# A change to a kernel

A Trainium2 kernel in raw Bass for eight cores. Each change is traced through the code before it is run; then its result is given, and at the end why.

## The inputs

From the reference program:

~~~python
kernel_name = 'mk_adj_preln_d1_adj_r2_325dd4'
~~~

The reference program's inputs, by name, type and shape, before any split over the cores:

~~~text
x: float32 [128, 120, 512]
adj: float32 [120, 120]
L0_gnn_W1: float32 [512, 128]
L0_gnn_b1: float32 [128]
L0_gnn_W2: float32 [128, 512]
L0_gnn_b2: float32 [512]
L0_gnn_g_w: float32 [128, 120]
L0_gnn_g_b: float32 [128]
L0_gnn_th_w: float32 [128, 120]
L0_gnn_th_b: float32 [128]
L0_gnn_ph_w: float32 [128, 120]
L0_gnn_ph_b: float32 [128]
L0_gnn_wo_w: float32 [120, 128]
L0_gnn_wo_b: float32 [120]
L0_gnn_bn_gamma: float32 [120]
L0_gnn_bn_beta: float32 [120]
L0_gnn_bn_mean: float32 [120]
L0_gnn_bn_var: float32 [120]
~~~

## The kernel

This version passes the check below. Parts that the changes do not touch are left out, as marked.

~~~python
import itertools
from contextlib import ExitStack
import numpy as np
import concourse.bass as bass
from concourse import mybir
from concourse.alu_op_type import AluOpType as ALU
F32, F32R = mybir.dt.float32, mybir.dt.float32r
ACT = mybir.ActivationFunctionType
AX = mybir.AxisListType.X
# ... lines 10 to 15 stand in the diff
STEPS = N - 2
FACTORS = 7
LEAF = 15
LEAF_AT = LEAF + 1
SWEEP_AT = LEAF_AT + 24
SLOTS = 12
SCHEDULE = (("Lk X2", "S", "rS", "A1", "Ln dp", "", "", "c", "cL c2", "Lmax e2", "t3 rE", "dlt"),
            ("", "", "", "", "den", "", "", "rden", "ns", "o", "nf f o2", "thr X1 rc2"))
LATE = ("Lk", "X2")
LATE_FROM = 52
SWEEPS = 48
TRIED_FIRST, TRIED, TRIED_LAST = 10, 16, 8
TRIED_MOST = max(TRIED_FIRST, TRIED, TRIED_LAST)
REFINE, LEAF_REFINE = (1, 3), 2
RUN = 15
RUNS = N // RUN
EPS = 2.0 ** -24
LN_EPS = 1e-5
BN_EPS = 1e-5
def shape_constants():
    p = np.arange(P)[:, None]
    n = np.arange(N)[None, :]
    parts = {
        "ident": p == np.arange(P)[None, :],
        "ones": np.ones((P, P)),
# ... lines 41 to 54 left out
class Chain:
    def __init__(self, engine, sem):
        self.engine, self.sem, self.n = engine, sem, 0
# ... lines 58 to 60 left out
    def wait(self, back=0):
        if self.n > back:
            self.engine.wait_ge(self.sem, self.n - back)
    def link(self, ins):
        self.mark(ins)
        self.wait()
# ... lines 67 to 70 left out
def gnn_block(nc, x, adj, W1, b1, W2, b2, g_w, g_b, th_w, th_b, ph_w, ph_b, wo_w, wo_b,
              bn_gamma, bn_beta, bn_mean, bn_var, consts, out):
    _, at = shape_constants()
    with ExitStack() as ctx:
# ... lines 75 to 78 left out
        def sem(name):
            return ctx.enter_context(nc.semaphore(name))
        bank = [ctx.enter_context(nc.psum_tensor(f"bank{i}", [P, 512], F32)) for i in range(8)]
# ... lines 82 to 84 left out
        ident, ones, above = (const(k) for k in ("ident", "ones", "above"))
        last, index, row_no, frac, spread, tiny = (
            const(k) for k in ("last", "index", "row", "frac", "spread", "tiny"))
        w1_sb = sb("w1_sb", P, DC, HID)
        w2_sb = sb("w2_sb", P, D)
        b2_row = sb("b2_row", 1, D)
        b2_all = sb("b2_all", P, D)
        b1_col = sb("b1_col", P, 1)
        gwb = sb("gwb", P, N1)
        thb = sb("thb", P, N1)
        phb = sb("phb", P, N1)
        wo_sb = sb("wo_sb", P, HID)
        bn = sb("bn", P, 8)
        bnw = sb("bnw", P, 8)
        woS = sb("woS", P, HID)
# ... lines 100 to 102 left out
        id1 = sb("id1", P, N1)
# ... lines 104 to 109 left out
        F = sb("F", P, 3 * (STEPS + 2) + 1)
# ... lines 111 to 167 left out
        PP = sb("PP", P, RUN + 1, 2 * RUNS)
        rP = sb("rP", P, RUN + 1, 2 * RUNS)
# ... lines 170 to 183 left out
        Y = sb("Y", P, BATCH * HID)
        yb = sb("yb", P, 2, HID)
# ... lines 186 to 194 left out
        w2H = sbr("w2H", P, D)
        w2L = sbr("w2L", P, D)
        fw = sb("fw", P, 3, HID)
        fwH = sbr("fwH", P, 3, HID)
        fwL = sbr("fwL", P, 3, HID)
# ... lines 200 to 216 left out
        s_setv = sem("setup_on_dve")
        s_ls = sem("leaf_sign_ready")
        s_bn = sem("batch_norm_ready")
# ... lines 220 to 231 left out
        s_xms = sem("x_factor_ready")
        s_colp = sem("column_half_updated")
        s_col = sem("column_updated")
        s_pg = sem("p_ready")
        s_qg = sem("q_ready")
        s_row = sem("update_rows")
        s_xrow = sem("update_x_rows")
        s_rx = sem("x_rows_copied")
        s_Aq = sem("matrix_half_updated")
        s_A = sem("matrix_updated")
        s_end = sem("first_entry")
        s_T = sem("tridiagonal_row_ready_and_spread")
        s_V = sem("reflectors_ready")
        s_G = sem("reflector_dots")
        s_L = sem("reflector_factor_ready")
        s_pw = sem("power_product")
        s_pc = sem("power_copied")
        s_Q = sem("transform_ready")
        s_lw = sem("leaf_square_ready")
        s_lr = sem("leaf_root_ready")
        s_leaf = sem("leaf_step")
        s_lm = sem("leaf_entry_before_last_ready")
        s_ld = sem("leaf_entries_multiplied")
        s_dp = sem("leaf_mean_ready")
# ... lines 256 to 261 stand in the diff
        s_lp = sem("sweeps_joined_on_dve")
        s_lq = sem("sweeps_joined_on_pe")
        s_tb = sem("leaf_results_turned_and_spread")
        s_lam = sem("largest_eigenvalue_spread")
        s_ind = sem("shifts_compared")
        s_cs = sem("shifts_counted")
        s_xl = [sem("x_loaded_0"), sem("x_loaded_1")]
        s_ysum = sem("row_sum_ready")
        s_ymean = sem("row_mean_ready")
        s_yrelu = sem("relu_ready")
        s_ysq = sem("square_sum_ready")
        s_yrstd = sem("rstd_ready")
        s_ytr = sem("relu_transposed")
        s_yev = sem("relu_transpose_copied")
        s_ymm = sem("first_product")
        s_pool = sem("pool_step")
        s_act = sem("act_step")
        s_fold = sem("folded_weights_ready")
        s_fp = sem("weights_turned_and_copied")
        s_ur = sem("vectors_turned_and_multiplied")
        s_hmm = sem("h_product")
        s_h = sem("h_ready")
        s_yb = sem("first_product_fetched")
        s_omm = sem("out_product")
# ... lines 286 to 320 left out
        def _(sp):
            sp.dma_start(A0[0:N, :], adj).then_inc(s_adj, 16)
            sp.dma_start(C[:, :], consts).then_inc(s_adj, 16)
            for i, v in enumerate((bn_gamma, bn_beta, bn_mean, bn_var, wo_b)):
                sp.dma_start(bn[0:N, i:i + 1], column(v, N)).then_inc(s_w, 16)
            sp.dma_start(b1_col[:, :], column(b1, HID)).then_inc(s_w, 16)
            for t, w, b in ((gwb, g_w, g_b), (thb, th_w, th_b), (phb, ph_w, ph_b)):
                sp.dma_start(t[:, 0:N], w).then_inc(s_w, 16)
                sp.dma_start(t[:, N:N1], column(b, HID)).then_inc(s_w, 16)
            sp.dma_start(wo_sb[0:N, :], wo_w).then_inc(s_w, 16)
            sp.dma_start(w1_sb[:, :, :], W1.rearrange("(c p) h -> p c h", p=P)).then_inc(s_w, 16)
            sp.dma_start(w2_sb[:, :], W2).then_inc(s_w, 16)
            sp.dma_start(b2_row[:, :], b2.rearrange("(o d) -> o d", o=1)).then_inc(s_w, 16)
# ... lines 334 to 342 left out
            for b in range(2, BATCH):
# ... lines 344 to 353 left out
            for b in range(2, BATCH):
                store(b - 2, b % 2)
                load_res(b, b % 2, True)
            for par in range(2):
                store(BATCH - 2 + par, par)
            for par in range(2):
                sp.wait_ge(s_st[par], 16 * (BATCH // 2))
        @block.vector
        def _(dve):
# ... lines 363 to 381 left out
            ch.mark(dve.tensor_copy(unit, ident[0:N, 0:N - 1][:, ::-1]))
            ch.mark(dve.tensor_reduce(col[0:N, 0:1], A, AX, ALU.add))
            ch.link(TT(L1[0:N, :], A, ident[0:N, 0:N], ALU.mult))
            ch.link(dve.tensor_reduce(col[0:N, 1:2], L1[0:N, :], AX, ALU.add))
            ch.link(TT(col[0:N, 2:3], col[0:N, 0:1], col[0:N, 1:2], ALU.subtract))
# ... lines 387 to 389 left out
            TS(L2[0:N, :], ident[0:N, 0:N], col[0:N, 7:8], None, ALU.mult).then_inc(s_setv, 1)
            ch.link(STT(out=L1[0:N, :], in0=ident[0:N, 0:N], scalar=col[0:N, 3:4], in1=A,
# ... lines 392 to 397 left out
            ch.link(TT(LQ[0:N, 0:N], bank[1][0:N, 0:N], LQ[0:N, 0:N], ALU.add))
            A1 = LQ[0:N, 0:N]
            ch.link(STT(out=A1, in0=A1, scalar=0.5, in1=ident[0:N, 0:N], op0=ALU.mult, op1=ALU.subtract))
# ... lines 401 to 602 left out
                pick = by_row(count, n, K)
                ch.mark(STT(out=Q, in0=Q, scalar=-1e25, in1=pick, op0=ALU.max, op1=ALU.mult))
                yield
                ch.mark(STT(out=B, in0=B, scalar=-1e25, in1=pick, op0=ALU.max, op1=ALU.mult))
                yield
                ch.wait(back=1)
                ch.mark(dve.tensor_reduce(dn, Q, AX, ALU.add))
                yield
                ch.wait(back=1)
                ch.mark(dve.tensor_reduce(up, B, AX, ALU.add))
                yield
                ch.mark(TS(al, a, lam, None, ALU.subtract))
                yield
                ch.wait(back=1)
                ch.mark(dve.reciprocal(ev[:, 4, 0:n - 1], dn[:, 0:n - 1]))
                yield
                ch.mark(dve.reciprocal(ev[:, 3, 1:n], up[:, 1:n]))
                yield
            def runs_begin():
                ch.mark(dve.tensor_copy(NE[:, 0, :], nE2[:, 0:N]))
                ch.mark(dve.tensor_copy(NE[:, 1, 1:N], nE2[:, 1:N][:, ::-1]))
                ch.mark(dve.memset(NE[:, 1, 0:1], 0.0))
                ch.mark(dve.memset(ZZ[:, 0:2, :, :], 0.0))
                ch.mark(dve.memset(RR[:, :, 0:1], 1.0))
# ... lines 627 to 633 stand in the diff
                    return t.rearrange("p g (b i) -> p (g b) i", i=RUN)[:, :, i].unsqueeze(2).broadcast_to([P, 2 * RUNS, 2])
                ch.mark(TT(zs_[:, 0, :, :], ZZ[:, 0, :, :], at_(NE, 0), ALU.mult))
                for i in range(RUN):
                    if i == 0:
                        ch.wait(back=1)
                    else:
                        ch.wait()
                    ch.mark(TT(zt[:, :, :], ZZ[:, i + 1, :, :], at_(DD, i), ALU.mult))
                    if i + 1 < RUN:
                        ch.mark(TT(zs_[:, (i + 1) % 2, :, :], ZZ[:, i + 1, :, :], at_(NE, i + 1), ALU.mult))
                    ch.wait(back=1 if i + 1 < RUN else 0)
                    ch.mark(TT(ZZ[:, i + 2, :, :], zt[:, :, :], zs_[:, i % 2, :, :], ALU.add))
                ch.wait()
                ends = ZZ[:, RUN:RUN + 2, :, :].rearrange("p i (g b) v -> p i g b v", g=2)
                ch.mark(dve.reciprocal(rr[:, :], ends[:, 0, :, 0, 0]))
                ch.wait()
                ch.mark(STT(out=RR[:, :, 1], in0=rr[:, :], scalar=1e30, in1=ends[:, 1, :, 0, 0], op0=ALU.min, op1=ALU.mult))
                ch.wait()
                for b in range(1, RUNS - 1):
                    ch.mark(TT(ry[:, 0, :, :], ends[:, :, :, b, 0], RR[:, :, b].unsqueeze(1).broadcast_to([P, 2, 2]), ALU.mult))
                    ch.wait()
                    ch.mark(TT(ry[:, 1, :, :], ry[:, 0, :, :], ends[:, :, :, b, 1], ALU.add))
                    ch.wait()
                    ch.mark(dve.reciprocal(rr[:, :], ry[:, 1, 0, :]))
                    ch.wait()
                    ch.mark(STT(out=RR[:, :, b + 1], in0=rr[:, :], scalar=1e30, in1=ry[:, 1, 1, :], op0=ALU.min, op1=ALU.mult))
                    ch.wait()
# ... lines 661 to 667 stand in the diff
                def run_view(v):
                    return v.rearrange("p (b i) -> p b i", i=RUN)
                up, dn, ru, rd = (ev[:, i, 0:N] for i in range(1, 5))
                for g, q, r in ((0, dn, rd), (1, up[:, ::-1], ru[:, ::-1])):
                    ch.mark(STT(out=run_view(q), in0=side(rP, g, 0), scalar=1e25, in1=side(PP, g, 1), op0=ALU.min, op1=ALU.mult))
                    ch.mark(STT(out=run_view(r), in0=side(rP, g, 1), scalar=1e25, in1=side(PP, g, 0), op0=ALU.min, op1=ALU.mult))
            def twisted(ch, n, e, an, refine, al, ends_too):
                _, up, dn, ru, rd, z = (ev[:, i, 0:n] for i in range(6))
                ch.wait()
                gam, oh2 = ev[:, 6, 0:n], ev[:, 7, 0:n]
                cum = ev[:, 6, 1:n + 1]
                gs, yt, yb, Pd, Pu = (XB[:, i, 0:n] for i in range(5))
                FD, FU = XB[:, 5, 1:n + 1], XB[:, 6, 0:n]
                if ends_too:
                    ch.mark(dve.reciprocal(rd[:, n - 1:n], dn[:, n - 1:n]))
                    yield
                    ch.mark(dve.reciprocal(ru[:, 0:1], up[:, 0:1]))
                    yield
                ch.mark(TT(gam, dn, up, ALU.add))
                yield
                ch.wait()
                ch.mark(TT(gs, gam, al, ALU.subtract))
                yield
                ch.wait()
# ... lines 692 to 901 left out
            def begin_part(k, i):
                if (k, i) >= held[0] and next(begin, None) == "turn":
                    turns.append(k if i < 2 else k + 1)
                    held[0] = turns[-1], SLOTS - 3
# ... lines 906 to 974 left out
                did("S", dve.tensor_reduce(S, L0, AX, ALU.add))
            lc = Chain(dve, s_leaf)
            begin, held = leaf_begin(), [(LEAF_AT, SLOTS // 2)]
# ... lines 978 to 1056 left out
            ch.link(TT(TR[0:1, 1:1 + STEPS], TR[0:1, 1:1 + STEPS], xy[0:1, :], ALU.mult))
# ... lines 1058 to 1061 left out
            TT(V[0:N, :], ident[0:N, 1:N - 1][:, ::-1], V[0:N, :], ALU.subtract).then_inc(s_V, 1)
            dve.wait_ge(s_T, 2)
            ch.link(dve.tensor_copy(T[:, :], bank[3][:, 0:2 * N + 1]))
            VV = bank[2][0:STEPS, 0:STEPS]
            dve.wait_ge(s_G, 1)
            ch.link(TT(VL[0:STEPS, :], VV, ident[0:STEPS, 0:STEPS], ALU.mult))
            ch.link(dve.tensor_reduce(dg[0:STEPS, 0:1], VL[0:STEPS, :], AX, ALU.add))
            ch.link(dve.reciprocal(dg[0:STEPS, 1:2], dg[0:STEPS, 0:1]))
            ch.link(TS(dg[0:STEPS, 2:3], dg[0:STEPS, 1:2], -2.0, None, ALU.mult))
# ... lines 1071 to 1087 left out
            def leaf_signs():
# ... lines 1089 to 1300 left out
                lc.wait()
                lc.mark(TS(fac, fac, -1.0, None, ALU.add))
                yield
                lc.wait()
                lc.mark(TS(fac, fac, nz, 1.0, ALU.mult, ALU.add))
                yield
                lc.wait()
                dve.tensor_tensor(lf[:, 500:501], sgnS, fac, ALU.mult).then_inc(s_ls, 1)
                yield
            beside = itertools.chain(late_sweeps(), leaf_signs())
            for _ in bisect(ch, 2, N, a, e, an, bank[2][:, 0:1]):
                next(beside, None)
            for _ in beside:
                pass
            runs_begin()
            is_low, is_high, centre, quarter, reach_, step_, middle, move, below_ = (bi[:, i:i + 1] for i in range(14, 23))
            ch.mark(TT(is_high, is_high, is_low, ALU.subtract))
            ch.mark(TS(quarter, w, 0.25, None, ALU.mult))
            ch.mark(STT(out=centre, in0=w, scalar=0.5, in1=lo, op0=ALU.mult, op1=ALU.add))
            ch.wait(back=2)
            ch.mark(TS(is_low, is_high, 0.5, None, ALU.mult))
            ch.wait()
            ch.mark(STT(out=lam, in0=is_low, scalar=w, in1=centre, op0=ALU.mult, op1=ALU.add))
            ch.mark(TT(is_high, is_high, is_high, ALU.mult))
# ... lines 1325 to 1331 stand in the diff
            ch.wait()
            ch.mark(TS(negative, ev[:, 2, 0:N], 0.0, None, ALU.is_lt))
            ch.mark(TT(reach_, reach_, reach_, ALU.mult))
            ch.wait(back=1)
            ch.link(dve.tensor_reduce(below_, negative, AX, ALU.add))
            ch.link(TS(below_, below_, row_no, None, ALU.is_le))
            ch.link(TS(below_, below_, -2.0, 1.0, ALU.mult, ALU.add))
            ch.mark(STT(out=middle, in0=below_, scalar=step_, in1=centre, op0=ALU.mult, op1=ALU.add))
            for _ in twisted(ch, N, e, an, REFINE[0], DD[:, 0, :], False):
                pass
            ch.link(TT(move, lam, middle, ALU.subtract))
# ... lines 1343 to 1349 stand in the diff
            dve.wait_ge(s_setv, 5)
            dve.wait_ge(s_ls, 2)
            in_half = {}
            def done(name, ins):
                ch.mark(ins)
                in_half[name] = ch.n
            def need(*names):
                dve.wait_ge(s_v, max(in_half[name] for name in names))
            ch.wait()
            done("gaps", TS(dAB, dAB, lam, None, ALU.subtract))
            done("masses", dve.tensor_reduce(sgn[:, 0:8], al.rearrange("p (c i) -> p c i", i=LEAF), AX, ALU.add))
            done("ends_A", TT(zAB[:, 0, :], ec[:, 0:7, LEAF - 1], zc[:, 0:7, LEAF - 2], ALU.mult))
            need("gaps")
            done("rgaps", dve.reciprocal(dAB, dAB))
            done("ends_B", TT(zAB[:, 1, :], eN[:, 1:8, 0], zc[:, 1:8, 1], ALU.mult))
            need("masses")
            done("mass", dve.tensor_tensor_scan(sgn[:, 8:16], sgn[:, 0:8], sgn[:, 0:8], 0.0, ALU.add, ALU.bypass))
            done("turned", TT(cz, cz, zc[:, 1:8, 0], ALU.mult))
            need("rgaps", "ends_B")
            done("ends", TT(zAB, zAB, dAB, ALU.mult))
            need("mass")
            done("inA", TS(ia[:, 0, :], sgn[:, 8:15], half, None, ALU.is_gt))
            need("turned")
            done("sum", TT(cz, cz, zc[:, 0:7, LEAF - 1], ALU.add))
# ... lines 1374 to 1421 left out
            TS(dgs[0:N, :], ident[0:N, 0:N], t0[0:N], None, ALU.mult).then_inc(s_setv, 1)
            dve.wait_ge(s_ur, 4)
            STT(out=uiT[0:N, :], in0=bank[2][0:N, 0:N], scalar=t0[0:N], in1=ident[0:N, 0:N], op0=ALU.mult,
# ... lines 1425 to 1428 left out
            ch.mark(dve.tensor_copy(fw[0:N1, 2, 0:N], bank[5][0:N1, 0:N]))
            ch.mark(dve.tensor_copy(woU[:, :], bank[5][:, 128:128 + N]))
            ch.wait(back=1)
            ch.mark(upper(fwH[0:N1, 2, 0:N], fw[0:N1, 2, 0:N]))
            ch.wait()
            lower(fwL[0:N1, 2, 0:N], fw[0:N1, 2, 0:N], fwH[0:N1, 2, 0:N]).then_inc(s_fold, 1)
            def keep_out(b, par):
# ... lines 1436 to 1438 left out
                TT(outA[0:N, :], bank[1][0:N, :], b2_all[0:N, :], ALU.add).then_inc(s_o, 1)
# ... lines 1440 to 1442 left out
                upper(outH[0:N1, par, :], outA[0:N1, :]).then_inc(s_oh, 1)
# ... lines 1444 to 1446 left out
            def lower_psi_g(b, par):
                dve.wait_ge(s_ps, b + 1)
                lower(psiL[0:N1, par, :], bank[2][0:N1, 0:HALF], psiH[0:N1, par, :]).then_inc(s_psl, 1)
# ... lines 1450 to 1499 left out
            for b in range(1, BATCH - 1):
                turn(b, b % 2)
            turn(BATCH - 1, 1, more=False)
            sums(BATCH - 1, 1)
            lower_probs(BATCH - 1, 1)
            residual(BATCH - 1, 1)
        @block.scalar
        def _(act):
            RX = bank[6], bank[1]
            def p_term(k):
# ... lines 1510 to 1513 left out
                act.activation(RPS[0:n, k % 2, 0:n], bank[0][0:n, 0:n], ACT.Copy,
                               scale=F[0:n, 3 * k + 3:3 * k + 4]).then_inc(s_rx, 1)
            def x_term(k):
# ... lines 1517 to 1519 left out
                act.activation(RXS[0:n, k % 2, 0:n], RX[k % 2][0:n, 0:n], ACT.Copy,
                               scale=qg[0:n, k:k + 1]).then_inc(s_rx, 1)
# ... lines 1522 to 1524 left out
            def leaf_sign(s):
                act.wait_ge(s_leaf, t3_done[s])
                act.activation(sd, t3, ACT.Sign, bias=tiny[0:1])
            def leaf_root(s):
                act.wait_ge(s_lw, s + 1)
                act.activation(root, dlt, ACT.Sqrt, scale=dlt, bias=e2).then_inc(s_lr, 1)
            def leaf_entries(s):
                act.wait_ge(s_lb, 2 * s + 1)
                act.activation(d_m, dlt, ACT.Identity, scale=2.0, bias=d_l).then_inc(s_lm, 1)
                act.activation(e2s, e2, ACT.Copy, scale=EPS ** -2)
                act.wait_ge(s_lm, s + 1)
                act.activation(dd, d_m, ACT.Abs, scale=d_l).then_inc(s_ld, 1)
            for k in range(STEPS):
                act.wait_ge(s_dx, k + 1)
                act.activation(sq[0:N - 1 - k, k:k + 1], bank[3][0:N - 1 - k, 3:4], ACT.Sqrt,
                               scale=4.0).then_inc(s_sq, 1)
# ... lines 1541 to 1555 left out
            act.activation(VT[0:STEPS, :], bank[6][0:STEPS, 0:N][:, ::-1], ACT.Copy)
            act.activation(WT[0:STEPS, :], bank[6][0:STEPS, 0:N], ACT.Copy).then_inc(s_pc, 1)
            act.wait_ge(s_pw, 2)
            act.activation(PT[0:STEPS, 0, :], bank[2][0:STEPS, 128:128 + STEPS], ACT.Copy).then_inc(s_pc, 1)
            for j in range(FACTORS):
                act.wait_ge(s_pw, j + 3)
                if j < FACTORS - 1:
                    act.activation(WT[0:STEPS, :], bank[6][0:STEPS, 0:N], ACT.Copy)
                    act.activation(PW[0:STEPS, 1 - j % 2, :], bank[2][0:STEPS, 0:STEPS], ACT.Copy)
                    act.activation(PT[0:STEPS, 1 - j % 2, :], bank[2][0:STEPS, 128:128 + STEPS],
                                   ACT.Copy).then_inc(s_pc, 1)
                else:
                    act.activation(WT[0:STEPS, :], bank[6][0:STEPS, 0:N][:, ::-1], ACT.Copy,
                                   scale=dg[0:STEPS, 2:3]).then_inc(s_pc, 1)
            act.wait_ge(s_pw, FACTORS + 3)
            act.activation(QT[0:N, :], bank[5][0:N, 0:N], ACT.Copy).then_inc(s_Q, 1)
# ... lines 1572 to 1575 left out
            def row_sum(b, par):
# ... lines 1577 to 1579 left out
                act.activation(scr[0:N, :], xin[0:N, par, :], ACT.Copy,
                               accum_out=st[0:N, par, 0:1]).then_inc(s_ysum, 1)
            def relu_squares(b, par):
# ... lines 1583 to 1585 left out
                act.activation(rl[0:N, par, :], xin[0:N, par, :], ACT.Relu,
                               bias=st[0:N, par, 1:2]).then_inc(s_yrelu, 1)
                act.wait_ge(s_ysum, b + 1)
                if b >= 2:
                    act.wait_ge(s_pool, b + POOL0 - 1)
                act.activation(scr[0:N, :], xin[0:N, par, :], ACT.Square, bias=st[0:N, par, 1:2],
                               accum_out=st[0:N, par, 2:3]).then_inc(s_ysq, 1)
            def keep_relu_t(b, par):
                act.wait_ge(s_ytr, b + 1)
                if b >= 2:
                    act.wait_ge(s_ymm, b - 1)
                act.activation(rlT[:, par, :, :], bank[7][:, 0:DC * N].rearrange("p (c n) -> p c n", c=DC),
                               ACT.Copy).then_inc(s_yev, 1)
            def keep_first(b, par):
                act.wait_ge(s_ymm, b + 1)
                act.wait_ge(s_yrstd, b + 1)
                act.activation(Y[0:N, b * HID:(b + 1) * HID], bank[1][0:N, 0:HID], ACT.Copy,
                               scale=st[0:N, par, 5:6]).then_inc(s_act, 1)
            def ln_turn(k, par):
                if 0 <= k < BATCH:
                    keep_first(k, par)
                if k + 3 < BATCH:
                    row_sum(k + 3, 1 - par)
                if -2 <= k < BATCH - 2:
# ... lines 1610 to 1627 stand in the diff
            act.activation(Yt[0:N, :], bank[1][0:N, 0:N], ACT.Copy).then_inc(s_ur, 1)
            act.wait_ge(s_ur, 3)
            act.activation(UR[0:N, :], bank[2][0:N, 0:N], ACT.Copy).then_inc(s_ur, 1)
            def stage1(b, par):
                act.wait_ge(s_hmm, b + 1)
                if b >= 2:
                    act.wait_ge(s_omm, b - 1)
                act.activation(hTH[:, par, :], bank[1][:, 0:N], ACT.Relu, bias=b1_col[:, :])
                act.activation(hT[:, par, :], bank[1][:, 0:N], ACT.Relu, bias=b1_col[:, :]).then_inc(s_h, 1)
            def stage1b(b, par):
                act.wait_ge(s_psmm, b + 1)
                if b >= 2:
                    act.wait_ge(s_fmm, b - 1)
                act.activation(psiH[0:N1, par, :], bank[2][0:N1, 0:HALF], ACT.Copy).then_inc(s_ps, 1)
                act.wait_ge(s_gtmm, b + 1)
                if b >= 2:
                    act.wait_ge(s_fin, b - 1)
                act.activation(gTH[:, par, :, :], bank[3][:, 0:2 * N].rearrange("p (m n) -> p m n", m=2),
                               ACT.Copy).then_inc(s_gt, 1)
            def softmax(b, par):
                if b >= 1:
                    act.wait_ge(s_pn, 2 * b)
                    act.wait_ge(s_rs, b)
                for c in range(DC):
                    if c % 2 == 0:
                        act.wait_ge(s_mx, 2 * b + c // 2 + 1)
                    act.activation(pr[:, c, :], bank[4 + c // 2][:, HALF * (c % 2):HALF * (c % 2 + 1)],
                                   ACT.Exp, bias=nmax[:, par, c:c + 1],
                                   accum_out=ssum[:, par, c:c + 1]).then_inc(s_exp, 1)
            def stage2(b, par):
                if b >= 1:
                    act.wait_ge(s_fin, b)
                for m in range(2):
                    act.wait_ge(s_ptmm, 2 * b + m + 1)
                    act.activation(prH[:, m, :], bank[6 + m][:, :], ACT.Copy).then_inc(s_pt, 1)
# ... lines 1663 to 1671 left out
            for b in range(1, BATCH - 1):
                turn(b, b % 2)
            turn(BATCH - 1, 1, more=False)
            stage2(BATCH - 1, 1)
        @block.gpsimd
        def _(pool):
# ... lines 1678 to 1713 left out
                if s < SWEEPS and not second:
                    pool.wait_ge(s_dp, s + 1)
                    pool.wait_ge(s_lb, 2 * s)
                    pool.tensor_tensor(d_l, dp, base, ALU.add).then_inc(s_lb, 1)
                elif s < SWEEPS:
                    pool.wait_ge(s_ns, s + 1)
                    pool.wait_ge(s_lb, 2 * s + 1)
                    pool.tensor_tensor(base, base, ns, ALU.subtract).then_inc(s_lb, 1)
            x_factor(0)
            for k in range(STEPS):
                c = slice(k, k + 1)
                m = N - 1 - k
                if k >= 1:
                    update(k - 1)
                pool.wait_ge(s_sb, k + 1)
                pool.wait_ge(s_rv, k + 1)
                pool.tensor_tensor(gam[0:m, c], SB[0:m, c], rv[0:m, c], ALU.mult).then_inc(s_gr, 1)
                pool.wait_ge(s_gr, 2 * k + 1)
                pool.tensor_tensor(gr[0:m, c], gam[0:m, c], rv[0:m, c], ALU.mult).then_inc(s_gr, 1)
                if k >= SWEEP_AT:
                    leaf_entry(k - SWEEP_AT)
            update(STEPS - 1)
            for half_sweep in range(STEPS - SWEEP_AT, 2 * SWEEPS):
                leaf_entry(half_sweep)
# ... lines 1738 to 1743 stand in the diff
                    pool.wait_ge(s_ysq, b - 1)
                pool.tensor_tensor(st[0:N, par, 1:2], st[0:N, par, 0:1], bi[0:N, 9:10],
                                   ALU.mult).then_inc(s_ymean, 1)
# ... lines 1747 to 1761 stand in the diff
            pool.wait_ge(s_bn, 1)
# ... lines 1763 to 1772 stand in the diff
                    pool.wait_ge(s_ptmm, 2 * b)
                for c in range(0, DC, DC // 2):
                    half_ = slice(c, c + DC // 2)
                    pool.tensor_tensor(prn[:, half_, :], pr[:, half_, :],
                                       rsum[:, par, half_].unsqueeze(2).broadcast_to([P, DC // 2, HALF]),
                                       ALU.mult).then_inc(s_pn, 1)
            def fetch(b, par):
                pool.wait_ge(s_act, b + 1)
                if b >= 2:
                    pool.wait_ge(s_hmm, b - 1)
                pool.tensor_copy(yb[0:N, par, :], Y[0:N, b * HID:(b + 1) * HID]).then_inc(s_yb, 1)
            def lower_out(b, par):
                pool.wait_ge(s_oh, b + 1)
                pool.tensor_tensor(outL[0:N1, par, :], outA[0:N1, :], outH[0:N1, par, :].bitcast(F32),
                                   ALU.subtract).then_inc(s_ol, 1)
            fetch(0, 0)
            fetch(1, 1)
            lower_out(0, 0)
            fetch(2, 0)
            lower_out(1, 1)
            normalise(0, 0)
            for b in range(2, BATCH - 2):
                fetch(b + 1, (b + 1) % 2)
                lower_out(b, b % 2)
                normalise(b - 1, (b - 1) % 2)
            fetch(BATCH - 1, 1)
            for b in (BATCH - 2, BATCH - 1):
                lower_out(b, b % 2)
                normalise(b - 1, (b - 1) % 2)
            normalise(BATCH - 1, 1)
        @block.tensor
        def _(pe):
# ... lines 1805 to 1807 left out
            mm(bank[0][0:N, 0:1], A0[0:N, :], ones[0:N, 0:1], start=True, stop=True).then_inc(s_setp, 1)
            pe.wait_ge(s_setv, 2)
            mm(bank[0][0:N, 0:N], ones[0:N, 0:N], L2[0:N, :], start=True, stop=True).then_inc(s_setp, 1)
            pe.wait_ge(s_setv, 3)
            pe.transpose(bank[1][0:N, 0:N], LQ[0:N, 0:N], ident[0:N, 0:N]).then_inc(s_setp, 1)
# ... lines 1813 to 1815 left out
            def count_shifts(call, n, to):
                pe.wait_ge(s_ind, call)
                mm(to[0:n], CC[0:N, 0:n], ones[0:N, 0:1], start=True, stop=True).then_inc(s_cs, 1)
            def spread_leaf():
                pe.wait_ge(s_lt, 2)
                mm(turned[:, 16:16 + 2 * LEAF + 1], ones[0:1, :], LR[0:1, :], start=True, stop=True).then_inc(s_lt, 1)
            def turn_leaf():
                pe.wait_ge(s_setv, 4)
                for i in range(3):
                    l_ = pe.transpose(turned[0:1, 64 + 16 * i:64 + 16 * i + LEAF], lv[0:LEAF, i:i + 1],
                                      ident[0:LEAF, 0:LEAF])
                l_.then_inc(s_tb, 1)
            def rows(k):
# ... lines 1829 to 1832 left out
                mm(bank[0][0:n, 0:n], spread(F[0:n, 3 * k + 4:3 * k + 5], n), ident[0:n, 0:n], start=True,
                   stop=True).then_inc(s_row, 1)
            def x_rows(k):
# ... lines 1836 to 1838 left out
                mm(RX[k % 2][0:n, 0:n], spread(F[0:n, 3 * k + 3:3 * k + 4], n), ident[0:n, 0:n], start=True,
                   stop=True).then_inc(s_xrow, 1)
            for k in range(STEPS):
# ... lines 1842 to 1854 left out
                if k == LEAF_AT - 1:
                    mm(turned[0:1, 0:1], LQ[0:N, N - 1:N], ident[0:N, N - 1:N], start=True, stop=True).then_inc(s_lt, 1)
# ... lines 1857 to 1864 left out
                mm(bank[5][0:m, k:k + 1], spread(cols[0:m, k:k + 1] if k >= 1 else LQ[0:m, m - 1:m], m), ident[0:m, m - 1:m], start=True,
# ... lines 1866 to 1868 left out
            mm(bank[3][0:1, 16:17], LQ[0:N, N - 1:N], ident[0:N, N - 1:N], start=True, stop=True).then_inc(s_end, 1)
            pe.wait_ge(s_T, 1)
            mm(bank[3][:, 0:2 * N + 1], ones[0:1, :], TR[0:1, :], start=True, stop=True).then_inc(s_T, 1)
            pe.wait_ge(s_V, 1)
            pe.transpose(bank[6][0:STEPS, 0:N], V[0:N, :], ident[0:N, 0:N]).then_inc(s_pw, 1)
            mm(bank[2][0:STEPS, 0:STEPS], V[0:N, :], V[0:N, :], start=True, stop=True).then_inc(s_G, 1)
            def reflectors():
                pe.wait_ge(s_L, 1)
                pe.transpose(bank[2][0:STEPS, 128:128 + STEPS], PW[0:STEPS, 0, :],
                             ident[0:STEPS, 0:STEPS]).then_inc(s_pw, 1)
# ... lines 1879 to 1887 left out
                mm(bank[5][0:N, 0:N], ident[0:N, 0:N], ident[0:N, 0:N], start=True, stop=False)
                mm(bank[5][0:N, 0:N], VT[0:STEPS, :], WT[0:STEPS, :], start=False, stop=True).then_inc(s_pw, 1)
            def transposes(b, par):
# ... lines 1891 to 1893 left out
                for c in range(DC):
                    last_ = pe.transpose(bank[7][:, c * N:(c + 1) * N], rl[0:N, par, c * P:(c + 1) * P],
                                         ident[0:N, 0:N])
                last_.then_inc(s_ytr, 1)
            def first_begin(b, par):
                pe.wait_ge(s_yev, b + 1)
                if b >= 1:
                    pe.wait_ge(s_act, b)
                for c in range(DC // 2):
                    mm(bank[1][0:N, 0:HID], rlT[:, par, c, :], w1_sb[:, c, :], start=c == 0, stop=False,
                       skip_group_check=True)
            def first_end(b, par):
                for c in range(DC // 2, DC):
                    last_ = mm(bank[1][0:N, 0:HID], rlT[:, par, c, :], w1_sb[:, c, :], start=False,
                               stop=c == DC - 1, skip_group_check=True)
                last_.then_inc(s_ymm, 1)
            def turn_sweeps():
                pe.wait_ge(s_Q, 1)
                pe.wait_ge(s_rec, 16)
                for i in range(2):
                    pe.transpose(bank[5][0:LEAF, 64 * i:64 * i + SWEEPS], RS[0:SWEEPS, 16 * i:16 * i + LEAF],
                                 ident[0:SWEEPS, 0:SWEEPS])
                pe.wait_ge(s_lp, 1)
                mm(bank[6][0:LEAF, 0:3 * (SWEEPS + 1)], ones[0:1, 0:LEAF],
                   RW[0:1, 1:4, :].rearrange("o g s -> o (g s)"), start=True, stop=True).then_inc(s_lq, 1)
            def join_sweeps():
                for g in range(4):
                    pe.wait_ge(s_lp, g + 2)
                    mm(bank[5][0:LEAF, 128:129], ones[0:LEAF, 0:LEAF],
                       PK[0:LEAF, 5, (g + 1) * SWEEPS // 4:(g + 1) * SWEEPS // 4 + 1], start=True, stop=True).then_inc(s_lq, 1)
                pe.wait_ge(s_lp, 6)
                mm(bank[3][0:1, 0:SWEEPS], ones[0:LEAF, 0:1], PK[0:LEAF, 3, 0:SWEEPS], start=True, stop=True)
                for i, v in enumerate((0, 1, 3)):
                    l_ = pe.transpose(bank[3][0:1, 64 + 16 * i:64 + 16 * i + LEAF], PC[0:LEAF, v:v + 1],
                                      ident[0:LEAF, 0:LEAF])
                l_.then_inc(s_lq, 1)
# ... lines 1930 to 1935 stand in the diff
            transposes(0, 0)
            transposes(1, 1)
            join_sweeps()
            pe.wait_ge(s_w1, 1)
# ... lines 1940 to 1945 stand in the diff
                    first_begin(k + 1, (k + 1) % 2)
# ... lines 1947 to 1957 stand in the diff
            pe.transpose(bank[1][0:N, 0:N], z, ident[0:N, 0:N]).then_inc(s_ur, 1)
            mm(bank[7][:, 0:1], last[0:N, :], lam, start=True, stop=True).then_inc(s_lam, 1)
            pe.wait_ge(s_ur, 2)
            mm(bank[2][0:N, 0:N], Yt[0:N, :], QT[0:N, :], start=True, stop=True).then_inc(s_ur, 1)
            pe.wait_ge(s_setv, 6)
            pe.wait_ge(s_ur, 4)
            mm(bank[1][0:N, 0:N], UR[0:N, :], dgs[0:N, :], start=True, stop=True).then_inc(s_setp, 1)
            pe.wait_ge(s_setv, 7)
            pe.wait_ge(s_fold, 1)
            mm(bank[5][0:N1, 0:N], id1[0:N, :], uiT[0:N, :], start=True, stop=True)
            mm(bank[5][:, 128:128 + N], woS[0:N, :], uiT[0:N, :], start=True, stop=True).then_inc(s_setp, 1)
            pe.wait_ge(s_setv, 8)
            def parts(to, a, b, start=True, stop=True):
                for i, (p, q) in enumerate(((0, 0), (1, 0), (0, 1))):
                    l_ = mm(to, a[p], b[q], start=start and i == 0, stop=stop and i == 2)
                return l_
            def h_of(b, par):
                if b >= 1:
                    pe.wait_ge(s_o, b)
                pe.wait_ge(s_yb, b + 1)
                mm(bank[1][:, 0:N], yb[0:N, par, :], U[0:N, :], start=True, stop=True).then_inc(s_hmm, 1)
            def out_of(b, par):
                pe.wait_ge(s_hl, b + 1)
                parts(bank[1][0:N, :], (hTH[:, par, :], hTL[:, par, :]), (w2H[:, :], w2L[:, :])).then_inc(s_omm, 1)
            def phi_g(b, par):
                pe.wait_ge(s_oh, b + 1)
                if b == 0:
                    pe.wait_ge(s_fold, 2)
# ... lines 1986 to 1988 left out
                oh_, ol_ = outH[0:N1, par, :], outL[0:N1, par, :]
                wh = [fwH[0:N1, i, :] for i in range(2)]
                wl = [fwL[0:N1, i, :] for i in range(2)]
# ... lines 1992 to 1998 left out
            def psi_gt(b, par):
                pe.wait_ge(s_ph, b + 1)
                mm(bank[2][0:N1, 0:HALF], thb[:, :], phP[:, par, :], start=True, stop=True).then_inc(s_psmm, 1)
# ... lines 2002 to 2006 left out
            def scores(b, par):
# ... lines 2008 to 2010 left out
                for c in range(DC):
                    cs_ = slice(c * P, (c + 1) * P)
                    l_ = parts(bank[4 + c // 2][:, HALF * (c % 2):HALF * (c % 2 + 1)],
                               (outH[0:N1, par, cs_], outL[0:N1, par, cs_]),
                               (psiH[0:N1, par, :], psiL[0:N1, par, :]))
                l_.then_inc(s_fmm, 1)
            def turn_probs(b, par):
                if b >= 1:
                    pe.wait_ge(s_ptl, 2 * b)
                for h in range(2):
                    pe.wait_ge(s_pn, 2 * b + h + 1)
                    for m in range(2):
                        for c in range(h * DC // 2, (h + 1) * DC // 2):
                            l_ = pe.transpose(bank[6 + m][:, c * P:(c + 1) * P],
                                              prn[:, c, m * P:(m + 1) * P], ident[:, :])
                        if h == 1:
                            l_.then_inc(s_ptmm, 1)
            def final_a(b, par):
                if b >= 1:
                    pe.wait_ge(s_res, b)
                parts(bank[0][0:N, :], (fwH[0:N1, 2, 0:N], fwL[0:N1, 2, 0:N]),
                      (outH[0:N1, par, :], outL[0:N1, par, :]), stop=False).then_inc(s_fa, 1)
# ... lines 2033 to 2056 left out
            for b in range(1, BATCH - 1):
                turn(b, b % 2)
            turn(BATCH - 1, 1, more=False)
            final_a(BATCH - 1, 1)
            turn_probs(BATCH - 1, 1)
            final_b(BATCH - 1, 1)
# ... lines 2063 to 2065 left out
def kernel(**inputs):
# ... lines 2067 to 2072 left out
    for name in _INS:
# ... lines 2074 to 2076 left out
        shape = (BATCH, N, D) if name == "x" else a.shape
# ... lines 2078 to 2081 left out
    args.append(nc.dram_tensor("out_0_dram", (BATCH, N, D), _mybir.dt.float32, kind="ExternalOutput").ap())
    gnn_block(nc, *args)
    x_all = arrays["in_x_dram"]
    in_maps = [{**arrays, "in_x_dram": _np.ascontiguousarray(x_all[c * BATCH:(c + 1) * BATCH])} for c in range(CORES)]
    r = _run(nc, in_maps, core_ids=list(range(CORES)))
    return _np.concatenate([r.results[c]["out_0_dram"] for c in range(CORES)], axis=0)
~~~

## The check

Each version is built for the chip and then run in the instruction-level simulator with its race detector on. The run must end, and the outputs must be finite and agree with the reference within bounds. A version can fail by a data race, a semaphore race, a deadlock, NaN or inf, wrong values, a read of memory that it has not written, or a refusal by the build. The simulator fills memory that was never written with NaN and refuses most reads of bytes that still belong to an earlier tile.

## Change 1, to the kernel above

~~~diff
--- before.py
+++ after.py
@@ -10,6 +10,7 @@
 P = 128
 N, D, HID, CORES = 120, 512, 128, 8
 BATCH = 128 // CORES
+HELD = BATCH - 3
 N1 = N + 1
 DC = D // P
 HALF = D // 2
@@ -256,6 +257,7 @@
         s_ns = sem("leaf_shift_ready")
         s_lb = sem("leaf_entry_ready")
         s_begin = sem("leaf_begin_step")
+        s_near = sem("last_factorisation_done")
         s_lt = sem("leaf_row_ready_and_spread")
         s_rd = sem("sweeps_done")
         s_rec = sem("sweeps_turned")
@@ -627,7 +629,7 @@
                 ch.wait()
                 ch.mark(dve.memset(ZZ[:, 1, :, 0:1], 1.0))
                 ch.mark(dve.memset(ZZ[:, 0, :, 1:2].rearrange("p (g b) v -> p g b v", g=2)[:, :, 1:RUNS, :], 1.0))
-            def factors(a):
+            def factors(a, held):
                 ch.mark(TS(DD[:, 0, :], a, lam, None, ALU.subtract))
                 ch.mark(TS(DD[:, 1, :], a[:, ::-1], lam, None, ALU.subtract))
                 def at_(t, i):
@@ -661,7 +663,12 @@
                 by_run = RR[:, :, :].rearrange("p g b -> p (g b)").unsqueeze(1).broadcast_to([P, RUN + 1, 2 * RUNS])
                 ch.link(TT(PP[:, :, :], ZZ[:, 1:RUN + 2, :, 0], by_run, ALU.mult))
                 ch.link(STT(out=PP[:, :, :], in0=PP[:, :, :], scalar=0.0, in1=ZZ[:, 1:RUN + 2, :, 1], op0=ALU.add, op1=ALU.add))
-                ch.link(TS(rP[:, :, :], PP[:, :, :], 1e-37, None, ALU.add))
+                guarded = TS(rP[:, :, :], PP[:, :, :], 1e-37, None, ALU.add)
+                if held:
+                    ch.link(guarded)
+                else:
+                    guarded.then_inc(s_near, 1)
+                    dve.wait_ge(s_near, 1)
                 ch.link(dve.reciprocal(rP[:, :, :], rP[:, :, :]))
                 def side(t, g, lo_):
                     return t[:, lo_:lo_ + RUN, g * RUNS:(g + 1) * RUNS].rearrange("p i b -> p b i")
@@ -1325,7 +1332,7 @@
             ch.wait()
             ch.mark(STT(out=reach_, in0=is_high, scalar=1.0, in1=quarter, op0=ALU.add, op1=ALU.mult))
             ch.mark(STT(out=step_, in0=is_high, scalar=-1.0, in1=quarter, op0=ALU.add, op1=ALU.mult))
-            factors(a)
+            factors(a, True)
             dve.wait_ge(s_tb, 2)
             dve.tensor_copy(sgn[0:N, 120:121], bank[3][0:N, 0:1]).then_inc(s_ls, 1)
             negative = rP.rearrange("p i b -> p (i b)")[:, 0:N]
@@ -1343,7 +1350,7 @@
             ch.link(TT(below_, move, move, ALU.mult))
             ch.link(STT(out=move, in0=below_, scalar=reach_, in1=move, op0=ALU.is_le, op1=ALU.mult))
             ch.link(TT(lam, move, middle, ALU.add))
-            factors(a)
+            factors(a, False)
             for _ in twisted(ch, N, e, an, REFINE[1], DD[:, 0, :], False):
                 pass
             TS(half, t0, 0.5, None, ALU.mult).then_inc(s_setv, 1)
@@ -1610,18 +1617,22 @@
                     keep_relu_t(k + 2, par)
                 if k + 3 < BATCH:
                     relu_squares(k + 3, 1 - par)
+            def fold():
+                act.wait_ge(s_fp, 1)
+                act.activation(fw[0:N1, 0:2, :], bank[3][0:N1, 0:2 * HID].rearrange("p (g h) -> p g h", g=2), ACT.Copy)
+                act.activation(fwH[0:N1, 0:2, :], bank[3][0:N1, 0:2 * HID].rearrange("p (g h) -> p g h", g=2), ACT.Copy)
+                act.activation(b2_all[:, :], bank[4][:, :], ACT.Copy)
+                act.activation(w2H[:, :], w2_sb[:, :], ACT.Copy)
+                act.wait_ge(s_bn, 4)
+                act.activation(woS[0:N, :], wo_sb[0:N, :], ACT.Copy, scale=bnw[0:N, 1:2])
+                act.activation(id1[0:N, 0:N], ident[0:N, 0:N], ACT.Copy)
+                act.activation(id1[0:N, N:N1], bnw[0:N, 3:4], ACT.Identity, scale=bnw[0:N, 1:2],
+                               bias=bn[0:N, 1:2]).then_inc(s_fp, 1)
             for k in range(-3, BATCH):
+                if k + 3 == HELD:
+                    fold()
+                    act.wait_ge(s_near, 1)
                 ln_turn(k, k % 2)
-            act.wait_ge(s_fp, 1)
-            act.activation(fw[0:N1, 0:2, :], bank[3][0:N1, 0:2 * HID].rearrange("p (g h) -> p g h", g=2), ACT.Copy)
-            act.activation(fwH[0:N1, 0:2, :], bank[3][0:N1, 0:2 * HID].rearrange("p (g h) -> p g h", g=2), ACT.Copy)
-            act.activation(b2_all[:, :], bank[4][:, :], ACT.Copy)
-            act.activation(w2H[:, :], w2_sb[:, :], ACT.Copy)
-            act.wait_ge(s_bn, 4)
-            act.activation(woS[0:N, :], wo_sb[0:N, :], ACT.Copy, scale=bnw[0:N, 1:2])
-            act.activation(id1[0:N, 0:N], ident[0:N, 0:N], ACT.Copy)
-            act.activation(id1[0:N, N:N1], bnw[0:N, 3:4], ACT.Identity, scale=bnw[0:N, 1:2],
-                           bias=bn[0:N, 1:2]).then_inc(s_fp, 1)
             act.wait_ge(s_setv, 5)
             act.activation(bi[:, 7:8], bi[:, 3:4], ACT.Sqrt).then_inc(s_setup, 1)
             act.wait_ge(s_ur, 1)
@@ -1738,6 +1749,11 @@
             pool.wait_ge(s_w, 16 * WEIGHTS)
             pool.tensor_scalar(w1_sb[:, :, :], w1_sb[:, :, :], float(D) ** 0.5, 1.0, ALU.mult,
                                ALU.mult).then_inc(s_w1, 1)
+            def fold():
+                pool.wait_ge(s_fp, 2)
+                pool.tensor_tensor(w2L[:, :], w2_sb[:, :], w2H[:, :].bitcast(F32), ALU.subtract)
+                pool.tensor_tensor(fwL[0:N1, 0:2, :], fw[0:N1, 0:2, :], fwH[0:N1, 0:2, :].bitcast(F32),
+                                   ALU.subtract).then_inc(s_fold, 1)
             def ln(b, par):
                 pool.wait_ge(s_ysum, b + 1)
                 if b >= 2:
@@ -1747,15 +1763,13 @@
                 pool.wait_ge(s_ysq, b + 1)
                 pool.tensor_tensor(st[0:N, par, 3:4], st[0:N, par, 2:3], bi[0:N, 10:11],
                                    ALU.add).then_inc(s_pool, 1)
+                if b == HELD - 1:
+                    fold()
                 pool.wait_ge(s_pool, b + POOL0 + 1)
                 if b >= 2:
                     pool.wait_ge(s_act, b - 1)
                 pool.tensor_tensor(st[0:N, par, 5:6], st[0:N, par, 3:4], bi[0:N, 8:9],
                                    ALU.pow).then_inc(s_yrstd, 1)
-            ln(0, 0)
-            ln(1, 1)
-            for b in range(2, BATCH):
-                ln(b, b % 2)
             gamma, mean, var, bias = (bn[0:N, i:i + 1] for i in (0, 2, 3, 4))
             pool.tensor_tensor(bnw[0:N, 0:1], var, bi[0:N, 13:14], ALU.add).then_inc(s_bn, 1)
             pool.tensor_tensor(bnw[0:N, 3:4], bias, mean, ALU.subtract).then_inc(s_bn, 1)
@@ -1763,10 +1777,10 @@
             pool.tensor_tensor(bnw[0:N, 2:3], bnw[0:N, 0:1], bi[0:N, 8:9], ALU.pow).then_inc(s_bn, 1)
             pool.wait_ge(s_bn, 3)
             pool.tensor_tensor(bnw[0:N, 1:2], bnw[0:N, 2:3], gamma, ALU.mult).then_inc(s_bn, 1)
-            pool.wait_ge(s_fp, 2)
-            pool.tensor_tensor(w2L[:, :], w2_sb[:, :], w2H[:, :].bitcast(F32), ALU.subtract)
-            pool.tensor_tensor(fwL[0:N1, 0:2, :], fw[0:N1, 0:2, :], fwH[0:N1, 0:2, :].bitcast(F32),
-                               ALU.subtract).then_inc(s_fold, 1)
+            ln(0, 0)
+            ln(1, 1)
+            for b in range(2, BATCH):
+                ln(b, b % 2)
             def normalise(b, par):
                 pool.wait_ge(s_rs, b + 1)
                 if b >= 1:
@@ -1930,6 +1944,11 @@
             def spread_sign():
                 pe.wait_ge(s_ls, 1)
                 mm(bank[3][0:N, 0:1], ones[0:1, 0:N], lf[0:1, 500:501], start=True, stop=True).then_inc(s_tb, 1)
+            def fold_begin():
+                pe.wait_ge(s_ls, 2)
+                pe.transpose(bank[3][0:N1, 0:HID], gwb[:, :], ident[:, :])
+                pe.transpose(bank[3][0:N1, HID:2 * HID], phb[:, :], ident[:, :])
+                mm(bank[4][:, :], ones[0:1, :], b2_row[0:1, :], start=True, stop=True).then_inc(s_fp, 1)
             reflectors()
             count_shifts(2, N, bank[2][:, 0:1])
             turn_sweeps()
@@ -1940,6 +1959,8 @@
             first_begin(0, 0)
             first_end(0, 0)
             for k in range(BATCH):
+                if k == HELD - 3:
+                    fold_begin()
                 if k + 2 < BATCH:
                     transposes(k + 2, k % 2)
                 if k + 1 < BATCH:
@@ -1947,11 +1968,6 @@
                     first_end(k + 1, (k + 1) % 2)
                 if k == 4:
                     spread_sign()
-            pe.wait_ge(s_ls, 2)
-            pe.wait_ge(s_act, BATCH)
-            pe.transpose(bank[3][0:N1, 0:HID], gwb[:, :], ident[:, :])
-            pe.transpose(bank[3][0:N1, HID:2 * HID], phb[:, :], ident[:, :])
-            mm(bank[4][:, :], ones[0:1, :], b2_row[0:1, :], start=True, stop=True).then_inc(s_fp, 1)
             pe.wait_ge(s_fp, 2)
             z, lam = ev[0:N, 5, 0:N], bi[0:N, 5:6]
             pe.wait_ge(s_setv, 5)
~~~

### Trace

1. The diff, hunk by hunk.
- Constants: `HELD = BATCH - 3`, with BATCH = 128 // 8 = 16, so HELD = 13.
- Semaphores: new `s_near`.
- DVE `factors(a, held)`: with `held` False the `rP` write increments `s_near` in place of the chain semaphore, and DVE waits `s_near` 1. First call True, second call False.
- ACT: the weight copies (banks 3 and 4; `fw`, `fwH`, `b2_all`, `w2H`, `woS`, `id1`) move into `fold()`, called before `ln_turn(10)` and followed by a wait on `s_near`.
- Pool: `fold()` (`w2L`, `fwL`) moves inside `ln(12)`. The batch-norm column work on `bnw` moves ahead of `ln(0)`.
- PE: `fold_begin()` (banks 3 and 4) moves to the top of trip k = 10. The removed block held `pe.wait_ge(s_ls, 2)` and `pe.wait_ge(s_act, BATCH)`. The first goes along; the second is gone.

2. `s_near`: one increment in the whole kernel, because only the second `factors` call passes False. `guarded.then_inc(s_near, 1)` then `dve.wait_ge(s_near, 1)` still puts the in-place reciprocal of `rP` after the write of `rP`. The chain count is one lower, and the next `ch.link` marks and waits for its own count, so the chain stays consistent. Both waiters ask for 1, which only that increment supplies.

3. Could ACT waiting for `s_near` block DVE? Before the second `factors`, DVE waits for `s_tb` 2. That comes from `spread_sign()` at PE trip k = 4, which needs `s_ls` 1 from DVE's `leaf_signs`. PE trips up to 4 need ACT turns near 4 or 5, and ACT stops only before turn 10. No printed DVE line between `s_tb` 2 and `s_near` waits for ACT. This does not close a cycle.

4. PE and ACT around trip 10.
- First trips: `first_begin(1)` at k = 0 waits `s_yev` 2 and `s_act` 1, given by ACT turns -1 and 0. These are untouched.
- Trip 9: `first_begin(10)` waits `s_yev` 11 (`keep_relu_t(10)`, turn 8) and `s_act` 10 (`keep_first(9)`, turn 9). ACT turn 9 is before the hold.
- Trip 10: `fold_begin` waits `s_ls` 2 from DVE, then sets `s_fp` to 1. ACT's `fold` waits for exactly that and for `s_bn` 4.
- Then `first_begin(11)` waits `s_act` 11, from ACT turn 10 after `s_near`. There is no circle.

5. Pool. Does the hold inside `ln(12)` starve ACT? It waits `s_fp` 2, given at the end of ACT's `fold`. Before that ACT has issued `row_sum(12)` and `relu_squares(12)` in turn 9, so `s_ysum` 13 and `s_ysq` 13 arrive. Turn 9's `relu_squares(12)` needs the mean of block 12, which Pool issues before the hold. The withheld `s_yrstd` 13 is first needed by `keep_first(12)`, after the fold. `s_bn` 4 is now reached before `ln(0)`. Had it stayed behind `ln(15)`, ACT would block; the move prevents that.

6. Moved `bnw` reads: `bn` comes through `pool.wait_ge(s_w, 16 * WEIGHTS)` just above. The writers of `bi[0:N, 13:14]` and `bi[0:N, 8:9]` are in lines left out.

7. Operands of the moved folds. PE reads `gwb`, `phb` and `b2_row` after `pe.wait_ge(s_w1, 1)`, which Pool sets after `s_w`. Bank 3's previous reader is DVE's copy of `bank[3][0:N, 0:1]`, whose increment is `s_ls` 2. `bank[4]` is touched by no printed layer-norm line. Pool's `w2L` and `fwL` follow `s_fp` 2. `s_fold` 1 can only be Pool's, since DVE's increment follows the bank 5 products that PE issues after `s_fold` 1.

8. The removed `pe.wait_ge(s_act, BATCH)`: what else did it order? The last loop products go to bank 1. At k = 14, `first_begin(15)` waits `s_act` 15, and `first_end(15)` raises `s_ymm` to 16. At k = 15 neither guarded block runs. ACT's `keep_first(15)` then waits `s_ymm` 16 and `s_yrstd` 16, and reads `bank[1][0:N, 0:HID]` into `Y`, raising `s_act` to 16.

9. What does PE do next? `pe.wait_ge(s_fp, 2)`, `pe.wait_ge(s_setv, 5)`, then `pe.transpose(bank[1][0:N, 0:N], z, ...)`. The write overlaps that read: partitions 0 to 119, columns 0 to 119 of bank 1. Before the change, `s_act` 16 stood in front; also `s_fp` 2 was raised by ACT after turn 15. Now `s_fp` 2 is raised before turn 10, so it says nothing of `keep_first(15)`.

10. Could `s_setv` 5 order it? It is raised by DVE's `TS(half, t0, 0.5, ...)`, after `factors(a, False)` and `twisted`. The printed part of that path waits only on DVE semaphores. ACT waits for DVE through `s_near`, the opposite direction. ACT after `s_near` has turns 10 to 15 to run, while DVE has the reciprocal and `twisted`, so the two run side by side. Part of `twisted` (lines from 692) is left out. The later `s_ur` waits come after the transpose. No printed wait orders write after read.

11. Effect: by the Trainium skill's PSUM page, a TensorE write and a ScalarE read in one bank and quadrant need a semaphore between them, and the hardware does not arbitrate. Bank 7 is safe: `bank[7][:, 0:1]` is written after `first_begin(15)` saw `s_yev` 16. `Y` block 15 is read by Pool after `s_act` 16, which is sound in itself. Only bank 1 is exposed.

12. Weighing. No deadlock was found, and the new semaphore is sound. The lost `s_act` 16 wait leaves PE's transpose of `z` into bank 1 unordered with ACT's read of the last first product. Timing might separate them, but nothing printed orders them, so a happens-before race detector should report it before any value is compared. The forecast is a data race on PSUM bank 1.

Verdict before the run: it fails with a data race (chance of passing: 9 in 100).

### Result

The version failed with a data race.

~~~text
PsumBankConflict: PSUM bank conflict (core 0): PE WRITE(bank1) and the earlier Activation READ(bank1) both use PSUM bank 1, partitions 0-31, and nothing orders them: the earlier instruction is Activation instruction #704 and engine PE is only synchronized with Activation instructions through #703.
Prior Instruction I-11444 : ACT Activation wait:S[rstd_ready]>=16 out=[dt.float32@Y_set+1920:[[2048, 120], [1, 128]]] in=[dt.float32@bank1_set:[[512, 120], [1, 128]], 0, dt.float32@st_set+13:[[16, 120], [1, 1]], 0] func=ActivationFunctionType.Copy  update:S[act_step]++1
Current Instruction I-16541 :  PE Matmult wait:S[setup_on_dve]>=5 out=[dt.float32@bank1_set:[[512, 120], [1, 120]]] in=[dt.float32@C_set:[[652, 120], [1, 120]], dt.float32@ev_set+610:[[976, 120], [1, 120]]] start_tensor_calc=True stop_tensor_calc=True is_transpose=True tile_size=(128, 128) tile_position=(0, 0)  update:S[vectors_turned_and_multiplied]++1
~~~

## Trying a fix

Steps 8 to 10 found this fault: the Activation read of bank1 waiting for `rstd_ready` 16 is `keep_first(15)`, and the PE write waiting for `setup_on_dve` 5 is the transpose of `z`. The repair must put `pe.wait_ge(s_act, BATCH)` before that transpose, after the loop, leaving `fold_begin()` early.

~~~diff
--- before.py
+++ after.py
@@ -1969,4 +1969,5 @@
                 if k == 4:
                     spread_sign()
+            pe.wait_ge(s_act, BATCH)
             pe.wait_ge(s_fp, 2)
             z, lam = ev[0:N, 5, 0:N], bi[0:N, 5:6]
~~~

`s_act` reaches 16 only when `keep_first(15)` has read bank 1, so the transpose of `z` is then ordered after it. ACT reaches that turn without the transpose: its hold needs `s_fp` 1 and `s_near` 1, both raised earlier, and `s_ymm` 16 precedes the wait, so no deadlock follows. The remaining risk is a second race among the moved folds, whose operands and banks partly rest on left-out lines; it seems small. Chance of passing: 87 in 100.

The patched version passed the check.

The pass confirms that `s_act` 16 gives the missing order and that the moved folds and the `s_near` hold build and end with it; the patched version was not run on a chip. The patch cures the fault: the transpose now follows ACT's read. It restores the deleted wait, so PE's `z` transpose and the PE work after it no longer run beside `keep_first(15)`; everything that the change moved stays where the change put it. Directly before the transpose would serve as well.

## Why change 1 failed

The rule comes from the Trainium skill's PSUM page: a TensorE write and a ScalarE read in one bank and quadrant need a semaphore between them. Before the change bank 1 had that order twice over: by the deleted wait, and by `s_fp` 2, which ACT raised only after its last turn. If the two overlapped, a chip could raise `PSUM_COLLISION` and give wrong data; whether they overlap there is not run.

The trace in hindsight. The forecast was right. Steps 8 to 10 decided it, and they hold. Step 6 left the writers of the `bi` columns to omitted lines, and step 10 left part of `twisted`. The message settles the latter, since nothing there ordered PE after the read. The patched version keeps the moved folds, the `s_near` hold and the early `bnw` work and passes, so in the simulator the doubts of steps 2 to 7 close, and no second fault was hidden behind the first.

To carry over. When a wait is deleted, or a semaphore is raised earlier than before, list every later access, in PSUM or SBUF, that conflicts with an earlier one and was ordered by it. For each, find an order that remains, through one semaphore, a chain of them or an explicit drain. In PSUM two engines in the same bank and quadrant conflict even at different addresses.
